# A change to a kernel

A Trainium2 kernel in raw Bass. Each change is traced through the code before it is run; then its result is given, and at the end why.

## The inputs

From the reference program:

~~~python
kernel_name = 'mk_prb_d4_jaxref_r8_2ae51d'
~~~

The reference program's inputs, by name, type and shape:

~~~text
L0_attn_x: float32 [16, 256, 128]
L0_attn_log_A: float32 [128, 64]
L0_attn_B_param: float32 [128, 64]
L0_attn_C_param: float32 [128, 64]
L0_attn_D_param: float32 [128]
L0_attn_log_dt: float32 [128]
L0_attn_ln_gamma: float32 [128]
L0_attn_ln_beta: float32 [128]
L0_attn_W_out: float32 [128, 128]
L0_attn_b_out: float32 [128]
L0_ffn_ln_scale: float32 [128]
L0_ffn_ln_bias: float32 [128]
L0_ffn_gate_w: float32 [8, 128]
L0_ffn_Wg: float32 [8, 128, 256]
L0_ffn_Wu: float32 [8, 128, 256]
L0_ffn_Wd: float32 [8, 256, 128]
L0_ffn_sWg: float32 [128, 256]
L0_ffn_sWu: float32 [128, 256]
L0_ffn_sWd: float32 [256, 128]
L1_attn_Wq: float32 [128, 128]
L1_attn_Wk: float32 [128, 128]
L1_attn_Wv: float32 [128, 128]
L1_attn_Wo: float32 [128, 128]
L1_attn_bo: float32 [128]
L1_ffn_w_gate: int32 [384, 128]
L1_ffn_w_up: int32 [384, 128]
L1_ffn_w_down: int32 [128, 384]
L2_attn_Wq: float32 [128, 128]
L2_attn_bq: float32 [128]
L2_attn_Wk: float32 [128, 128]
L2_attn_bk: float32 [128]
L2_attn_Wv: float32 [128, 128]
L2_attn_bv: float32 [128]
L2_attn_Wo: float32 [128, 128]
L2_attn_bo: float32 [128]
L2_ffn_w1_w: float32 [512, 128]
L2_ffn_w1_s: float32 [512]
L2_ffn_w2_w: float32 [512, 128]
L2_ffn_w2_s: float32 [512]
L2_ffn_h1_w: float32 [512, 512]
L2_ffn_h1_s: float32 [512]
L2_ffn_h2_w: float32 [512, 512]
L2_ffn_h2_s: float32 [512]
L2_ffn_w3_w: float32 [128, 512]
L2_ffn_w3_s: float32 [128]
L3_attn_Wq: float32 [128, 128]
L3_attn_Wk: float32 [128, 128]
L3_attn_Wv: float32 [128, 128]
L3_attn_Wo: float32 [128, 128]
L3_ffn_cn_w1: float32 [128, 128]
L3_ffn_cn_b1: float32 [128]
L3_ffn_cn_w2: float32 [128, 64]
L3_ffn_cn_b2: float32 [64]
L3_ffn_cn_w3: float32 [64, 32]
L3_ffn_cn_b3: float32 [32]
L3_ffn_cn_w4: float32 [32, 1]
L3_ffn_cn_b4: float32 [1]
L3_ffn_gc_w1: float32 [128, 64]
L3_ffn_gc_b1: float32 [64]
L3_ffn_gc_w2: float32 [64, 32]
L3_ffn_gc_b2: float32 [32]
L3_ffn_gc_w3: float32 [32, 1]
L3_ffn_gc_b3: float32 [1]
L3_ffn_adaptive_range: float32 [1]
~~~

## The kernel

This version passes the check below. Parts that the changes do not touch are left out, as marked.

~~~python
from contextlib import ExitStack
import concourse.bass as bass
from concourse import mybir
F32 = mybir.dt.float32
F16 = mybir.dt.float16
I32 = mybir.dt.int32
ALU = mybir.AluOpType
ACT = mybir.ActivationFunctionType
AX = mybir.AxisListType
P = 128
BATCH, SEQ, DM = 16, 256, 128
TILES = BATCH * SEQ // P
CHUNK = 512
NCH = BATCH * SEQ // CHUNK
TPC = CHUNK // P
NST = 64
NE = 8
INTER = 256
IT = INTER // P
HEADS, HD = 16, 8
NG = 4
EPS = 1e-5
ZEROS = 1024
MASKED = -60000.0
def sl(i, n):
    return bass.ds(i, n)
# ... lines 27 to 33 left out
    def sem(self, name):
        s = self.stage_sems.enter_context(self.nc.semaphore(name))
        self.used.append(s)
        return s
# ... lines 38 to 46 left out
    def sb(self, name, shape, dt=F32, ctx=None):
        return (ctx or self.ctx).enter_context(self.nc.sbuf_tensor(name, shape, dt))
# ... lines 49 to 51 left out
    z_ready, turned = k.sem(f"{tag}_z"), k.sem(f"{tag}_turned")
# ... lines 53 to 92 left out
XQ = 4
QT = TILES // XQ
PAIRS, N_EX = (NE + 1) * IT, NE + 1
CH = 8
STEPS = DM // CH
KD = 16
U32 = mybir.dt.uint32
TOKENS = BATCH * SEQ
ROW, SENT = DM + 16, DM + 2
BLOCKS = (2 * TOKENS + NE * (P - 1)) // P
# ... lines 103 to 112 stand in the diff
    w_hi = {n: sb(f"w_hi_{n}", [P, (NE + 1) * INTER], F16) for n in "gu"}
    w_lo = {n: sb(f"w_lo_{n}", [P, (NE + 1) * INTER], F16) for n in "gu"}
# ... lines 115 to 121 stand in the diff
    lags_i, lags = sb("lags_i", [P, 2, KD], I32), sb("lags", [P, 2, KD])
# ... lines 123 to 129 stand in the diff
    powers = powers_then_rows[:].rearrange("p (h c b) -> p h c b", h=2, b=KD)
    xg = powers_then_rows[:, 0:XR * TPC * SENT].rearrange("p (m b w) -> p m b w", m=XR, w=SENT)
# ... lines 132 to 135 left out
    v2, std2, s2 = sb("second_var", [P, TILES]), sb("second_std", [P, TILES]), sb("second_rstd", [P, TILES])
    gs, bias = sb("gate_scaled", [P, NE]), sb("gate_bias", [P, P])
    pr, first, second, tmp = (sb(f"gate_{n}", [P, TILES, NE]) for n in ("p", "first", "second", "tmp"))
    red, inv, top = sb("gate_red", [P, TILES]), sb("gate_inv", [P, TILES]), sb("gate_top", [P, 2, TILES])
    chosen = sb("gate_chosen", [P, TILES * NE], F16)
# ... lines 141 to 152 stand in the diff
    passed = scratch[0:1, 0:BLOCKS * NE].rearrange("p (b e) -> p b e", e=NE)
    sg, h = sb("ex_sg", [P, 2, CHUNK]), sb("ex_h_sb", [P, 3, IT, CHUNK])
    BLANK = BLOCKS * ROW // 4
    no_row = h[:].rearrange("p a b c -> p (a b c)")[:, 0:BLANK]
    ids, row_weight = sb("rows_back_to", [P, YR, TPC], U32), sb("rows_weight", [P, YR, TPC])
    xqh, xql = (xh[:, m * 2 * CHUNK:(m + 1) * 2 * CHUNK].rearrange("p (m t) -> p m t", m=2) for m in range(2))
    ysc = xl[:].bitcast(F32).rearrange("p (m b c) -> p m b c", m=YR, c=DM)
    st, mv, std, rstd = k.st, k.mv, k.std, k.rstd
# ... lines 161 to 163 left out
    ssm_in, gate_in, ln_in = k.sem("ssm_weights_in"), k.sem("gate_weights_in"), k.sem("ln_weights_in")
    gu_in = [k.sem(f"gate_up_in{m}") for m in range(2)]
    wds_in, wd_in, wout_in, rate_in, row_in = k.sem("shared_down_in"), k.sem("down_in"), k.sem("w_out_in"), k.sem("ssm_rate_in"), k.sem("ssm_row_in")
    const, ident_made, ids_set = k.sem("constants"), k.sem("ident_made"), k.sem("token_ids")
    stats_done, aggr_done, std_done = k.sem("n0_stats"), k.sem("n0_aggr"), k.sem("n0_std")
    rstd_done, z_ready, turned, xT_ready = k.sem("n0_rstd"), k.sem("n0_z"), k.sem("n0_turned"), k.sem("n0_xT")
    v2_done, std2_done, s2_done = k.sem("second_v"), k.sem("second_s"), k.sem("second_r")
# ... lines 171 to 173 left out
    k_stored, zero_set, rows_set = k.sem("ssm_stored"), k.sem("ssm_zeroed"), k.sem("stacked_rows_set")
# ... lines 175 to 177 left out
    slots_ready, map_ready = k.sem("slots_ready"), k.sem("map_ready")
    rows_blank, id_moved = k.sem("rows_blank"), k.sem("id_moved")
# ... lines 180 to 187 stand in the diff
    down_mm, acc_done = k.sem("ex_down"), k.sem("ex_acc")
    xg_in, q_turned = [k.sem(f"rows_in{m}") for m in range(XR)], k.sem("rows_turned")
# ... lines 190 to 196 stand in the diff
    lg = k.ps[:, LOGITS, 0:TILES * NE].rearrange("p (t e) -> p t e", e=NE)
    lg_parts = k.ps[:, LOGITS, 0:TILES * NE].rearrange("p (g c t e) -> p g c t e", g=2, c=4, e=NE)
    pick_rows = k.ident[:].rearrange("p (c f) -> p c f", f=32)[:, :, 0:NE]
# ... lines 200 to 204 left out
    def zt(t):
        return z[:, t, 0:DM]
# ... lines 207 to 214 stand in the diff
            xs = d["L0_attn_x"].rearrange("b (h p) d -> p (b h) d", p=P)
            def column(dst, src, sem):
                sp.dma_start(dst[:], src.rearrange("(p a) -> p a", a=1)).then_inc(sem, 16)
            def everywhere(dst, src, sem):
                sp.dma_start(dst[:], bass.AP(tensor=src.tensor, offset=src.offset, ap=[[0, P], [1, DM]])).then_inc(sem, 16)
            def load_x(q):
                sp.dma_start(k.x[:, q * QT:q * QT + QT, :], xs[:, q * QT:q * QT + QT, :]).then_inc(x_in[q], 16)
# ... lines 222 to 232 left out
            for n in "gu":
                sp.dma_start(wg[n][:, PARTS[0]], d["L0_ffn_sW" + n]).then_inc(gu_in[0], 16)
# ... lines 235 to 242 stand in the diff
                             d["L0_ffn_W" + n].rearrange("e p i -> p e i")).then_inc(gu_in[1], 16)
            for e in range(NE):
                sp.dma_start(wd[:, e * IT * DM:(e + 1) * IT * DM].rearrange("p (t d) -> p t d", t=IT),
                             d["L0_ffn_Wd"][e].rearrange("(t p) d -> p t d", p=P)).then_inc(wd_in, 16)
            sp.dma_start(w_out[:], d["W_outT"]).then_inc(wout_in, 16)
            sp.wait_ge(ids_set, 3)
            sp.dma_start(rows_in.rearrange("(p n) w -> p (n w)", p=P).rearrange("p (m w) -> p m w", m=4),
                         no_row.unsqueeze(1).to_broadcast([P, 4, BLANK])).then_inc(rows_blank, 16)
            sp.wait_ge(zero_set, 1)
            sp.dma_start(k.kpad[:, SEQ:KPAD], zero[:]).then_inc(k_stored, 16)
            sp.wait_ge(k_copied, 2)
            for j in range(4):
# ... lines 255 to 268 stand in the diff
                    sp.dma_start(yv[s, j], ysb[32 * j:32 * j + BATCH, s % 2]).then_inc(y_stored[s % 2], 16)
            def load_rows(q):
                if q >= XR:
                    sp.wait_ge(q_turned, q - XR + 1)
                    sp.wait_ge(ids_done, q - XR + 1)
# ... lines 274 to 284 stand in the diff
                if c >= 2:
                    sp.wait_ge(o_mm, c - 1)
                sp.dma_start(yc[:, c % 2].rearrange("d (b t) -> d b t", b=2),
                             k.yT[:, 2 * c:2 * c + 2, :]).then_inc(yc_in[c % 2], 16)
            load_y(0)
            for m in range(2):
# ... lines 291 to 328 stand in the diff
            pool.memset(k.ident16[:], 0.0).then_inc(const, 1)
            pool.memset(k.eps[:], EPS).then_inc(const, 1)
            pool.iota(lags_i[:, 0, :], pattern=[[-KD, KD]], base=SEQ - KD, channel_multiplier=0)
            pool.iota(lags_i[:, 1, :], pattern=[[-1, KD]], base=KD - 1, channel_multiplier=0).then_inc(const, 1)
            pool.iota(order_i[:], pattern=[[-1, NE]], base=NE, channel_multiplier=0).then_inc(const, 1)
            pool.wait_ge(const, 5)
            for m in (k.ident, k.ident16):
                pool.affine_select(out=m[:], in_=m[:], compare_op=ALU.not_equal, fill=1.0, base=0,
                                   pattern=[[-1, P]], channel_multiplier=1).then_inc(ident_made, 1)
# ... lines 338 to 340 left out
            pool.iota(marks_i[:, TILES:TILES + BLOCKS], pattern=[[1, BLOCKS]], base=0,
                      channel_multiplier=0).then_inc(ids_set, 1)
# ... lines 343 to 346 left out
            pool.tensor_copy(z[:, :, DM], marks_i[:, TILES + BLOCKS:]).then_inc(ids_set, 1)
            pool.memset(zero[:], 0.0).then_inc(zero_set, 1)
            pool.memset(z[:, :, SENT:], 0.0).then_inc(ids_set, 1)
            pool.memset(k.zero16[:], 0.0)
            pool.memset(ones16[:], 1.0).then_inc(const, 1)
            pool.memset(before[:], 1.0).then_inc(const, 1)
# ... lines 353 to 359 stand in the diff
                               base=0, pattern=[[0, 4], [-1, P]], channel_multiplier=1)
            pool.wait_ge(ids_set, 7)
            pool.wait_ge(z_ready, TILES)
            pool.wait_ge(rows_blank, 16)
            for n in range(2):
                pool.wait_ge(slots_ready, n + 1)
# ... lines 366 to 386 left out
        def _(act):
# ... lines 388 to 418 left out
            for c in range(NCH):
                at = slice(c * CHUNK, (c + 1) * CHUNK)
# ... lines 421 to 426 stand in the diff
                    act.wait_ge(h_ready, n - 1)
                act.activation(sg[:, n % 2, 0:cols], k.ps[:, GB[n % 2], 0:cols], ACT.Silu).then_inc(sg_ready, 1)
            act.wait_ge(k_mm, 1)
            for half in range(2):
                act.activation(kn[:, half, :], k.ps[:, KB[half], 0:SEQ], ACT.Copy).then_inc(k_copied, 1)
            def copy_y(s):
# ... lines 433 to 438 left out
                bank = k.ps[:, CB[m], :]
                back = bass.AP(tensor=bank.tensor, offset=bank.offset + SEQ - 1,
                               ap=[list(bank.ap[0]), [SEQ, 2], [-1, SEQ]])
                act.activation(ysb[:, m], back, ACT.Copy).then_inc(y_copied, 1)
            high_parts(1)
# ... lines 444 to 449 stand in the diff
                copy_y(s)
            def rows_high(q):
                cols = blocks(q) * P
                act.wait_ge(q_turned, q + 1)
                act.wait_ge(up_mm, (NCH + max(q - 1, 0)) * IT)
                act.activation(xqh[:, q % 2, 0:cols], k.ps[:, ROWS_B, 0:cols], ACT.Copy).then_inc(q_hi, 1)
            def copy_out(q):
# ... lines 457 to 459 left out
                for b in range(blocks(q)):
                    ins = act.activation(ysc[:, q % YR, b, :], k.ps[:, OB[q % 2], b * P:b * P + P], ACT.Copy,
                                         scale=row_weight[:, q % YR, b:b + 1])
                ins.then_inc(out_copied, 1)
            rows_high(0)
            for q in range(QUADS):
# ... lines 466 to 475 stand in the diff
                pe.wait_ge(step, 2)
                for half in range(2):
                    at = slice(64 * half, 64 * half + 64)
                    for n, a in enumerate((nr, cb)):
                        ins = pe.matmul(rates[at, n, :], a[at, :], k.ident[at, at], start=True, stop=True)
# ... lines 481 to 509 left out
            def kernel_sums():
# ... lines 511 to 520 left out
                for half in range(2):
                    for j in range(4):
                        o = k.ps[32 * j:32 * j + KD, KB[half], 0:SEQ].rearrange("p (c b) -> p c b", b=KD)[:, :, KD - 1]
                        row = (half * 4 + j) * KD
                        ins = pe.matmul(o, at_zero[:], d_row[:, row:row + KD], start=False, stop=True,
# ... lines 526 to 532 stand in the diff
                pe.matmul(totals, ones16[:, 0:P], chosen[:], start=True, stop=True, skip_group_check=True).then_inc(rank_mm, 1)
            def product(bank, n, it, c):
                at = slice(c * CHUNK, (c + 1) * CHUNK)
                own = slice(NE * INTER + it * P, NE * INTER + it * P + P)
                hi, lo = (part[n][:, own] for part in (w_hi, w_lo))
# ... lines 538 to 551 left out
            def down(g, own=None):
                if g >= NCH + 2:
                    pe.wait_ge(out_copied, g - NCH - 1)
                elif g >= 2:
                    pe.wait_ge(acc_done, g - 1)
                elif g == 1:
                    pe.wait_ge(slots_ready, 2)
# ... lines 559 to 589 stand in the diff
                ins.then_inc(o_mm, 1)
            turn_logits()
            kernel_sums()
            ranks()
            pe.wait_ge(w_lo_done, 2)
# ... lines 595 to 614 left out
            def quad(q, own, it):
                n = (NCH + q) * IT + it
                for name, bank, free, made in (("g", GB[n % 2], sg_ready, gate_mm), ("u", UB[n % 2], h_ready, up_mm)):
# ... lines 618 to 661 stand in the diff
            dve.memset(k.ps[:], 0.0)
            def statistics(q):
                dve.wait_ge(x_in[q], 16)
                for t in range(q * QT, q * QT + QT):
                    dve.bn_stats(st[:, t, :], k.x[:, t, :]).then_inc(stats_done, 1)
                dve.wait_ge(stats_done, q * QT + QT)
# ... lines 668 to 754 left out
            def slots():
# ... lines 756 to 772 left out
                for n, own in enumerate((first, second)):
                    link(dve.tensor_tensor(tmp[:], own[:], pos, ALU.mult))
                    link(dve.tensor_reduce(slot_f[:], tmp[:], AX.X, ALU.add))
                    dve.tensor_copy(slot[:, n, :], slot_f[:]).then_inc(slots_ready, 1)
                    dve.wait_ge(slots_ready, n + 1)
            def map_blocks():
# ... lines 779 to 794 stand in the diff
                    dve.wait_ge(rows_blank, 16)
                if g >= 3 and it == 0:
# ... lines 797 to 799 left out
                dve.tensor_tensor(h[:, g % 3, it, 0:cols], sg[:, n % 2, 0:cols], k.ps[:, UB[n % 2], 0:cols],
                                  ALU.mult).then_inc(h_ready, 1)
            def residual(c):
                at = slice(c * TPC, c * TPC + TPC)
# ... lines 804 to 811 stand in the diff
                dve.tensor_tensor(xc, xc, k.ps[:, OB[c % 2], :].rearrange("p (t c) -> p t c", c=P),
                                  ALU.add).then_inc(acc_done, 1)
            def add_out(c):
                dve.wait_ge(o_mm, c + 1)
                dve.wait_ge(x_plus, 2 * c + 2)
                xc = k.x[:, c * TPC:c * TPC + TPC, :]
                dve.tensor_tensor(xc, xc, k.ps[:, CB[1], :].rearrange("p (t c) -> p t c", c=P),
                                  ALU.add).then_inc(o_added, 1)
            def rows_low(q):
                cols = blocks(q) * P
                dve.wait_ge(q_hi, q + 1)
                if q >= YR:
                    dve.wait_ge(out_sent[q % YR], q // YR * TPC * 16)
                dve.tensor_tensor(xql[:, q % 2, 0:cols], k.ps[:, ROWS_B, 0:cols], xqh[:, q % 2, 0:cols],
# ... lines 826 to 838 stand in the diff
            def low_part(c):
                at = slice(c * CHUNK, (c + 1) * CHUNK)
# ... lines 841 to 846 left out
            pick(first, pr, top[:, 0, :])
            pick_second()
            gate_weights()
# ... lines 850 to 862 stand in the diff
                    map_blocks()
# ... lines 864 to 882 stand in the diff
    def __init__(self, k, tag, ctx):
        self.tag = tag
        self.qs, self.ks = k.stacked[tag]
# ... lines 886 to 888 left out
        self.hi = k.sb(f"{tag}_hi_sb", [P, HB, 2, CHUNK], F16, ctx=ctx)
        self.lo = k.sb(f"{tag}_lo_sb", [P, HB, 2, CHUNK], F16, ctx=ctx)
# ... lines 891 to 900 left out
def front(k, at, z_out, wq, wk, wv, aggregated):
    nc, tag = k.nc, at.tag
    aggr_done, std_done, rstd_done = k.sem(f"{tag}_aggr"), k.sem(f"{tag}_std"), k.sem(f"{tag}_rstd")
    z_ready, turned, xT_ready = k.sem(f"{tag}_z"), k.sem(f"{tag}_turned"), k.sem(f"{tag}_xT")
# ... lines 905 to 908 left out
    hi, lo, stored = at.hi, at.lo, at.stored
    with nc.Block() as block:
# ... lines 911 to 994 left out
        def _(sp):
# ... lines 996 to 999 left out
            def store(c):
                sp.wait_ge(lo_done, c * 2 + 2)
                for dst, n, high, low in ((at.qs, 0, slice(0, 2), 2), (at.ks, 1, slice(0, 3, 2), 1)):
# ... lines 1003 to 1005 left out
                    sp.dma_start(to[:, low, :], lo[:, c % HB, n, :]).then_inc(stored[c % HB], 16)
            for c in range(NCH):
                store(c)
                if c == 2:
                    sp.wait_ge(stored[0], 64)
# ... lines 1011 to 1017 stand in the diff
    s_in, v_set, blk_set = at.s_in, at.v_set, at.blk_set
# ... lines 1019 to 1024 left out
    t_in = [k.sem(f"{tag}_tin{m}") for m in range(2)]
# ... lines 1026 to 1029 left out
    with ExitStack() as st, nc.Block() as block:
# ... lines 1031 to 1052 left out
        def _(sp):
# ... lines 1054 to 1060 left out
            def load_k(batch):
                b, m = b_of(batch), batch[1]
                sp.wait_ge(t_mm, b * 12 + 1)
                src = at.of_batch(at.ks, b)
                sp.dma_start(kst[m][:], src).then_inc(t_in[m], 16)
            def load_q(batch):
                b, m = b_of(batch), batch[1]
                src = at.of_batch(at.qs, b)
# ... lines 1069 to 1071 left out
            def step(new, mid, old, done):
                if new is not None and not (isinstance(new[0], int) and new[0] == 0):
                    load_scores(new)
                if mid is not None:
                    b = b_of(mid)
                    load_k(mid)
                    sp.wait_ge(m_copied, b + 1)
                    sp.dma_start(at.qs[0:P:HD, 3, sl(b, 1), :].rearrange("c b t -> c (b t)"),
# ... lines 1080 to 1085 stand in the diff
                pool.tensor_tensor(k.x[:], k.x[:], bo[:].unsqueeze(1).to_broadcast([P, TILES, DM]),
                                   ALU.add).then_inc(bias_added, 1)
# ... lines 1088 to 1093 left out
            def keep_past(batch, g):
                b = b_of(batch)
                for n, blk in ((0, p0[:, g, :, 0:P]), (2, p1[:, g, :, :])):
                    pool.wait_ge(p_ready, 2 + b * 12 + g * 3 + n + 1)
                    pool.sem_inc(mask_turn, 1)
                    pool.affine_select(out=blk, in_=blk, compare_op=ALU.is_ge, fill=0.0, base=0,
                                       pattern=[[0, 4], [1, P]], channel_multiplier=-1).then_inc(p_masked, 1)
# ... lines 1101 to 1137 left out
            def values(batch, g):
                h, m = batch
                pe.wait_ge(p_ready, 2 + b_of(batch) * 12 + g * 3 + 3)
                pe.wait_ge(p_masked, b_of(batch) * 8 + g * 2 + 2)
                pe.wait_ge(cx_ready, b_of(batch) * NG + g + 2)
                for j in range(4):
                    o = k.ps[32 * j:32 * j + 32, PV_B, 0:SEQ]
                    pe.matmul(o, va[m][:, 0, 4 * g + j, :], p0[:, g, j, :], start=True, stop=False)
                    ins = pe.matmul(o[:, P:SEQ], va[m][:, 1, 4 * g + j, :], p1[:, g, j, :], start=False, stop=True)
                ins.then_inc(pv_mm, 1)
# ... lines 1148 to 1296 left out
    gate_mm, up_mm, sg_ready, h_ready = k.sem("f1_gate"), k.sem("f1_up"), k.sem("f1_silu"), k.sem("f1_h")
    down_mm, added, stats_done = k.sem("f1_down"), k.sem("f1_add"), k.sem("f1_stats")
# ... lines 1299 to 1384 left out
    prep, scaled = k.sem("l2_prep"), k.sem("l2_w3_and_bias")
# ... lines 1386 to 1388 left out
    a_mm, sg_ready, h_ready = k.sem("f2_a"), k.sem("f2_sg"), k.sem("f2_h")
    hi1_done, lo1_done = k.sem("f2_h1_hi"), k.sem("f2_h1_lo")
    b_mm, g1_done, hi2_done, lo2_done = k.sem("f2_b"), k.sem("f2_g1"), k.sem("f2_h2_hi"), k.sem("f2_h2_lo")
    c_mm, g2_done, d_mm, x_added = k.sem("f2_c"), k.sem("f2_g2"), k.sem("f2_d"), k.sem("f2_x")
    OUT_B, W_B = 4, (5, 6, 7)
    scale = 1.0 / float(HD) ** 0.5
# ... lines 1395 to 1497 left out
                    def silu(t):
                        act.wait_ge(a_mm, i * 8 + 2 * t + 1)
                        act.wait_ge(h_ready, i * 4 + t + 1)
                        act.activation(sg[:, t % 2, :], k.ps[:, t % 2, :], ACT.Silu,
                                       scale=w["s1"][:, t:t + 1]).then_inc(sg_ready, 1)
# ... lines 1503 to 1553 left out
                        dve.scalar_tensor_tensor(out=h1[:, t, :], in0=k.ps[:, 2 + t % 2, :], scalar=w["s2"][:, t:t + 1],
                                                 in1=sg[:, t % 2, :], op0=ALU.mult, op1=ALU.mult).then_inc(h_ready, 1)
# ... lines 1556 to 1626 left out
    for part, name in ((k.w_hi, "hi"), (k.w_lo, "lo")):
# ... lines 1628 to 1676 left out
GT = GC * TPC
def coupling(k, beta, z):
    nc, w = k.nc, k.w
    G = range(GROUPS)
# ... lines 1681 to 1685 left out
    out_ready, x_plus = [k.sem(f"c_out{g}") for g in G], [k.sem(f"c_xplus{g}") for g in G]
    x_final, stored = k.sem("c_x_final"), k.sem("out_stored")
    HT = GT // 2
# ... lines 1689 to 1832 left out
    k.beta, k.nbeta = k.sb("beta_b", [P, BATCH], ctx=c), k.sb("minus_beta", [P, BATCH], ctx=c)
    k.nalpha = k.sb("minus_alpha", [P, 1], ctx=c)
def layer3(k):
    w, beta = k.w, k.beta
# ... lines 1837 to 1845 left out
UPTO = 99
def layer1_weights(k, c, weight, everywhere):
# ... lines 1848 to 1853 left out
    weight(c, "f1_down", [P, KT1, DM], d["f1_downT"].rearrange("(t p) c -> p t c", p=P), I32)
def layer1(k, l2):
    w = k.w
    with ExitStack() as a:
# ... lines 1858 to 1864 stand in the diff
    with ExitStack() as ctx:
        k = Program(nc, ctx, dram, out)
        k.ps = ctx.enter_context(nc.psum_tensor("banks", [P, 8, 512], F32))
        k.x = k.sb("x_res", [P, TILES, DM])
        k.xT = k.sb("xnT", [P, BATCH * SEQ])
# ... lines 1870 to 1876 stand in the diff
        k.yT = nc.dram_tensor("conv_out", (DM, BATCH, SEQ), F32).ap()
        k.stacked = {tag: tuple(nc.dram_tensor(f"{tag}_{n}_stacked", (P, ROWS, BATCH, SEQ), F16).ap() for n in "qk")
                     for tag in ("at1", "at3")}
        k.w, k.loads, k.w_hi, k.w_lo = {}, [], {}, {}
        def weight(c, name, shape, src, dt=F32):
            k.w[name] = k.sb("w_" + name, shape, dt, ctx=c)
            k.loads.append((k.w[name][:], src))
        def column(c, name, src):
            weight(c, name, [P, 1], src.rearrange("(p a) -> p a", a=1))
        def everywhere(c, name, src):
            weight(c, name, [P, DM], bass.AP(tensor=src.tensor, offset=src.offset, ap=[[0, P], [1, DM]]))
        k.late = {}
        for layer, declare in ((1, lambda: layer1_weights(k, ctx, weight, everywhere)),
# ... lines 1890 to 1892 left out
            k.late[layer] = (ctx.enter_context(nc.semaphore(f"weights{layer}_arrived")), k.loads)
# ... lines 1894 to 1949 left out
~~~

## The check

Each version is built for the chip and then run in the instruction-level simulator with its race detector on. The run must end, and the outputs must be finite and agree with the reference within bounds. A version can fail by a data race, a semaphore race, a deadlock, NaN or inf, wrong values, a read of memory that it has not written, or a refusal by the build. The simulator fills memory that was never written with NaN and refuses most reads of bytes that still belong to an earlier tile.

## Change 1, to the kernel above

~~~diff
--- before.py
+++ after.py
@@ -103,10 +103,15 @@
 QUADS = -(-BLOCKS // TPC)
 NO_ROW = 2.0 * TOKENS
 XR, YR = 3, 4
-AHEAD = 6
+AHEAD = 3
+def set_stacked_rows(sp, k, tag, keys, done):
+    zeros = k.zero16[:, 0:SEQ].unsqueeze(1).to_broadcast([P, BATCH, SEQ])
+    sp.dma_start(k.stacked[tag][keys][:, 3], zeros).then_inc(done, 16)
+def set_stacked_ones(sp, k, tag, done):
+    ones = k.ones16[0:HEADS].unsqueeze(1).to_broadcast([HEADS, BATCH, SEQ])
+    sp.dma_start(k.stacked[tag][1][0:P:HD, 3], ones).then_inc(done, 16)
 def layer0(k, ctx):
     nc, d = k.nc, k.dram
-    k.late0 = [late for layer, late in k.late.items() if 0 < layer < UPTO]
     sb = lambda name, shape, dt=F32: k.sb(name, shape, dt, ctx=ctx)
     shared = sb("gate_up_then_toeplitz", [P, 2 * (NE + 1) * INTER])
     wg = {n: shared[:, m * (NE + 1) * INTER:(m + 1) * (NE + 1) * INTER] for m, n in enumerate("gu")}
@@ -115,7 +120,8 @@
     wd = sb("w_Wd", [P, (NE + 1) * IT * DM])
     w_out, gate = sb("w_W_out", [P, DM]), sb("w_gate", [P, NE])
     ffn_scale, ffn_bias, log_dt = (sb(f"w_{n}", [P, 1]) for n in ("ffn_scale", "ffn_bias", "log_dt"))
-    gamma, beta, b_out = (sb(f"w_{n}", [P, DM]) for n in ("gamma", "beta", "b_out"))
+    gamma, beta, b_out = sb("w_gamma", [P, 1]), sb("w_beta", [P, 1]), sb("w_b_out", [P, DM])
+    w_beta = sb("w_W_out_beta", [P, DM])
     log_A, B, C = (sb(f"w_{n}", [P, NST]) for n in ("log_A", "B", "C"))
     z = sb("xn_tok", [P, TILES, ROW])
     xh, xl = sb("ex_x_hi", [P, BATCH * SEQ], F16), sb("ex_x_lo", [P, BATCH * SEQ], F16)
@@ -123,7 +129,8 @@
     order_i, order = sb("order_i", [P, NE], I32), sb("order", [P, NE])
     marks_i, marks = sb("marks_i", [P, 2 * TILES + BLOCKS], I32), sb("marks", [P, TILES + BLOCKS])
     filled_levels, block_of = marks[:, 0:TILES], marks[:, TILES:TILES + BLOCKS]
-    before, ones16 = sb("tokens_ahead", [P, P], F16), sb("ones16", [P, SEQ], F16)
+    before, ones16 = sb("tokens_ahead", [P, P], F16), k.ones16
+    ones, anti = sb("ones", [P, P]), sb("anti_triangle", [P, P])
     dt, ea, nr, cb = sb("ssm_dt", [P, 1]), sb("ssm_ea", [P, NST]), sb("ssm_nr", [P, NST]), sb("ssm_cb", [P, NST])
     rate_T = sb("ssm_rate_T", [P, 2, P // 2])
     powers_then_rows = sb("ssm_powers", [P, 2 * (P // 2) * KD])
@@ -141,12 +148,14 @@
     weight = sb("gate_weight", [P, 2, TILES])
     slot_f, slot = sb("slot_f", [P, TILES]), sb("slot", [P, 2, TILES], U32)
     ends = sb("expert_ends", [P, 2, 4 + NE])
-    map_f, expert_map = sb("expert_map_f", [1, BLOCKS]), sb("expert_map", [1, BLOCKS], I32)
-    toe = shared[:, 0:2 * CH * SEQ].rearrange("p (m c t) -> p m c t", m=2, c=CH)
+    map_f, expert_map = sb("expert_map_f", [1, BLOCKS]), sb("expert_map", [1, BLOCKS, IT], I32)
+    toe = [a.rearrange("p (c t) -> p c t", c=CH) for a in (powers_then_rows[:], shared[:, 0:CH * SEQ],
+                                                          shared[:, CH * SEQ:2 * CH * SEQ])]
     yg = shared[:, 0:YR * 2 * CHUNK].rearrange("p (m k t c) -> p m k t c", m=YR, k=2, c=DM)
     ysb = sb("conv_ysb", [P, 2, 2, SEQ])
     yc = sb("conv_chunk", [P, 2, CHUNK])
     so_far = ysb[:].rearrange("p a b c -> p (a b c)")[:, 0:2 * 48 * NE].rearrange("p (m t e) -> p m t e", m=2, e=NE)
+    kernel_rows, sums, y_bias = (a[:].rearrange("p t e -> p (t e)") for a in (pr, tmp, second))
     scratch = yc[:].rearrange("p a b -> p (a b)")
     levels = scratch[:, 0:NE * TILES].rearrange("p (e j) -> p e j", e=NE)
     pos = scratch[:, NE * TILES:2 * NE * TILES].rearrange("p (t e) -> p t e", e=NE)
@@ -180,8 +189,10 @@
     rows_sent = [k.ctx.enter_context(nc.semaphore(f"rows_sent{m}")) for m in range(2)]
     x_plus, w_hi_done, w_lo_done = k.sem("x_plus"), k.sem("w_hi"), k.sem("w_lo")
     hi_done, lo_done = k.sem("ex_xh"), k.sem("ex_xl")
-    scaled, u_ready = k.sem("conv_scaled"), k.sem("conv_u")
-    t_in = [k.sem(f"conv_toeplitz{m}") for m in range(2)]
+    u_ready, x_copied = k.sem("conv_u"), k.sem("x_copied")
+    t_in = [k.sem(f"conv_toeplitz{m}") for m in range(3)]
+    rows_back, folded = k.sem("kernel_rows_back"), k.sem("W_out_folded")
+    sums_mm, sums_copied, bias_mm, bias_ready = k.sem("kernel_sums"), k.sem("kernel_sums_copied"), k.sem("beta_out"), k.sem("beta_out_ready")
     c_mm, y_copied, y_stored = k.sem("conv_mm"), k.sem("conv_y"), [k.sem(f"conv_stored{m}") for m in range(2)]
     yc_in, o_mm, o_added = [k.sem(f"out_in{m}") for m in range(2)], k.sem("out_mm"), k.sem("out_added")
     gate_mm, up_mm, sg_ready, h_ready = k.sem("ex_gate"), k.sem("ex_up"), k.sem("ex_silu"), k.sem("ex_h")
@@ -190,7 +201,7 @@
     q_hi, q_lo, ids_done = k.sem("rows_hi_done"), k.sem("rows_lo_done"), k.sem("rows_ids")
     out_copied = k.sem("expert_out_copied")
     out_sent = [k.ctx.enter_context(nc.semaphore(f"expert_out_sent{m}")) for m in range(YR)]
-    yg_in, sum_mm, combined = [k.sem(f"outs_in{m}") for m in range(YR)], k.sem("outs_summed"), k.sem("combined")
+    yg_in, sum_mm = [k.sem(f"outs_in{m}") for m in range(YR)], k.sem("outs_summed")
     GB, UB, OB, CB = (0, 1), (2, 3), (4, 5), (6, 7)
     LOGITS, RANKS, RATES, KB, RAW, ROWS_B = 4, 5, 3, (7, 6), (6, 7), 6
     PARTS = (slice(NE * INTER, N_EX * INTER), slice(0, NE * INTER))
@@ -207,8 +218,14 @@
     def blocks(q):
         return min(TPC, BLOCKS - q * TPC)
     def out_chunk(q):
-        c = q - 2
+        c = q - 3
         return c if 0 <= c < NCH else None
+    def toe_slot(s):
+        return s % 3 if s < STEPS - 1 else 1
+    def toe_loads(s):
+        return sum(toe_slot(n) == toe_slot(s) for n in range(s + 1))
+    def toe_before(s):
+        return max((n for n in range(s) if toe_slot(n) == toe_slot(s)), default=None)
     with nc.Block() as block:
         @block.sync
         def _(sp):
@@ -235,8 +252,8 @@
             sp.dma_start(wd[:, NE * IT * DM:].rearrange("p (t d) -> p t d", t=IT),
                          d["L0_ffn_sWd"].rearrange("(t p) d -> p t d", p=P)).then_inc(wds_in, 16)
             sp.dma_start(d_row[:], d["D_row"].rearrange("(a p) -> a p", a=1)).then_inc(row_in, 16)
-            everywhere(gamma, d["L0_attn_ln_gamma"], ln_in)
-            everywhere(beta, d["L0_attn_ln_beta"], ln_in)
+            column(gamma, d["L0_attn_ln_gamma"], ln_in)
+            column(beta, d["L0_attn_ln_beta"], ln_in)
             everywhere(b_out, d["L0_attn_b_out"], ln_in)
             for n in "gu":
                 sp.dma_start(wg[n][:, PARTS[1]].rearrange("p (e i) -> p e i", i=INTER),
@@ -255,14 +272,11 @@
                 dst = bass.AP(tensor=k.kpad.tensor, offset=j * KPAD, ap=[[KD, KD], [4 * KPAD, 2 * KD], [1, KD]])
                 sp.dma_start(dst, kn[32 * j:32 * j + KD].rearrange("p h (c b) -> p (h c) b", b=KD)).then_inc(k_stored, 16)
             sp.wait_ge(k_stored, 80)
-            sp.wait_ge(w_lo_done, 4)
             def toeplitz(s):
-                if s >= STEPS:
-                    return
-                if s >= 2:
-                    sp.wait_ge(c_mm, s - 1)
+                if toe_before(s) is not None:
+                    sp.wait_ge(c_mm, toe_before(s) + 1)
                 src = bass.AP(tensor=k.kpad.tensor, offset=s * CH * KPAD, ap=[[1, P], [KPAD, CH], [1, SEQ]])
-                sp.dma_start(toe[:, s % 2], src).then_inc(t_in[s % 2], 16)
+                sp.dma_start(toe[toe_slot(s)], src).then_inc(t_in[toe_slot(s)], 16)
             def store_y(s):
                 sp.wait_ge(y_copied, s + 1)
                 for j in range(4):
@@ -274,11 +288,18 @@
                 src = rows_in[q * CHUNK:q * CHUNK + blocks(q) * P, 0:SENT].rearrange("(b p) w -> p b w", p=P)
                 sp.dma_start(xg[:, q % XR, 0:blocks(q), :], src).then_inc(xg_in[q % XR], 16)
             toeplitz(0)
+            sp.wait_ge(w_lo_done, 4)
             toeplitz(1)
+            toeplitz(2)
+            sp.wait_ge(slots_ready, 2)
+            sp.dma_start(kernel_rows, k.kpad[:, 0:SEQ]).then_inc(rows_back, 16)
             for s in range(STEPS):
-                toeplitz(s + 2)
+                if s + 3 < STEPS - 1:
+                    toeplitz(s + 3)
+                if s == STEPS - 3:
+                    toeplitz(STEPS - 1)
                 store_y(s)
-            sp.wait_ge(map_ready, 1)
+            sp.wait_ge(map_ready, IT)
             for m in range(2):
                 sp.wait_ge(y_stored[m], STEPS // 2 * 64)
             def load_y(c):
@@ -291,38 +312,31 @@
                 sp.wait_ge(rows_sent[m], TILES * 16)
             for q in range(XR):
                 load_rows(q)
-            late = [(arrived, dst, from_dram) for arrived, weights in k.late0 for dst, from_dram in weights]
-            each_time = -(-len(late) // (QUADS - XR))
+            arrived, late = k.late[1]
             for q in range(QUADS):
                 c = out_chunk(q + 1)
                 if c:
                     load_y(c)
                 if q + XR < QUADS:
                     load_rows(q + XR)
-                for arrived, dst, from_dram in late[q * each_time:(q + 1) * each_time]:
+                for dst, from_dram in late[q:q + 1]:
                     sp.dma_start(dst, from_dram).then_inc(arrived, 16)
-                if q == 11:
-                    sp.wait_ge(zero_set, 2)
-                    zeros = k.zero16[:, 0:SEQ].unsqueeze(1).to_broadcast([P, BATCH, SEQ])
-                    ones = ones16[0:HEADS].unsqueeze(1).to_broadcast([HEADS, BATCH, SEQ])
-                    for stacks in k.stacked.values():
-                        for dst in stacks:
-                            sp.dma_start(dst[:, 3], zeros).then_inc(rows_set, 16)
-                    sp.wait_ge(rows_set, 64)
-                    for _, ks in k.stacked.values():
-                        sp.dma_start(ks[0:P:HD, 3], ones).then_inc(rows_set, 16)
+                if q in (9, 11):
+                    set_stacked_rows(sp, k, "at1", q == 11, rows_set)
+                if q == 14:
+                    sp.wait_ge(rows_set, 32)
+                    set_stacked_ones(sp, k, "at1", rows_set)
             for m in range(YR):
                 sp.wait_ge(out_sent[m], sum(blocks(q) for q in range(m, QUADS, YR)) * 16)
             for c in range(NCH):
                 if c >= YR:
-                    sp.wait_ge(combined, c - YR + 1)
+                    sp.wait_ge(sum_mm, c - YR + 1)
                 for n in range(2):
                     at = n * TOKENS + c * CHUNK
                     sp.dma_start(yg[:, c % YR, n], rows_out[at:at + CHUNK, :].rearrange("(t p) c -> p t c", p=P)
                                  ).then_inc(yg_in[c % YR], 16)
-            sp.wait_ge(rows_set, 96)
-            for arrived, weights in k.late0:
-                sp.wait_ge(arrived, 16 * len(weights))
+            sp.wait_ge(rows_set, 48)
+            sp.wait_ge(arrived, 16 * len(late))
         @block.gpsimd
         def _(pool):
             pool.memset(k.ident[:], 0.0).then_inc(const, 1)
@@ -353,7 +367,11 @@
             pool.memset(at_zero[:, 0:KD - 1], 0.0)
             pool.memset(at_zero[:, KD - 1:KD], 1.0).then_inc(zero_set, 1)
             pool.memset(k.mask_qk[:], 0.0).then_inc(const, 1)
-            pool.wait_ge(const, 10)
+            pool.memset(ones[:], 1.0)
+            pool.memset(anti[:], 1.0).then_inc(const, 1)
+            pool.wait_ge(const, 11)
+            pool.affine_select(out=anti[:], in_=anti[:], compare_op=ALU.is_ge, fill=0.0, base=1 - P,
+                               pattern=[[1, P]], channel_multiplier=1).then_inc(ident_made, 1)
             pool.affine_select(out=before[:], in_=before[:], compare_op=ALU.is_ge, fill=0.0, base=-1,
                                pattern=[[1, P]], channel_multiplier=-1).then_inc(ident_made, 1)
             pool.affine_select(out=k.mask_qk[:], in_=k.mask_qk[:], compare_op=ALU.is_ge, fill=MASKED,
@@ -421,6 +439,12 @@
                 act.activation(xh[:, at], k.xT[:, at], ACT.Copy).then_inc(hi_done, 1)
             act.wait_ge(chain, 4)
             act.activation(pr[:], pr[:], ACT.Exp).then_inc(exped, 1)
+            def second_norm(tiles):
+                for t in tiles:
+                    act.activation(u[t % 2][:, t // 2, :], zt(t), ACT.Copy, scale=s2[:, t:t + 1]).then_inc(u_ready, 1)
+            act.wait_ge(s2_done, 1)
+            act.wait_ge(z_ready, TILES)
+            second_norm(range(TILES // 2))
             def silu(n, cols=CHUNK):
                 act.wait_ge(gate_mm, n + 1)
                 if n >= 2:
@@ -444,6 +468,8 @@
             for c in range(NCH):
                 for it in range(IT):
                     silu(c * IT + it)
+                if c == 0:
+                    second_norm(range(TILES // 2, TILES))
                 if c >= 3:
                     copy_y(c - 3)
             for s in range(NCH - 3, STEPS):
@@ -466,10 +492,14 @@
                 silu((NCH + q) * IT, blocks(q) * P)
                 if q + 1 < QUADS:
                     rows_high(q + 1)
-                silu((NCH + q) * IT + 1, blocks(q) * P)
                 if q:
                     copy_out(q - 1)
+                silu((NCH + q) * IT + 1, blocks(q) * P)
             copy_out(QUADS - 1)
+            for c in range(NCH):
+                act.wait_ge(stats_done, TILES + c * TPC + TPC)
+                act.activation(k.x[:, c * TPC:c * TPC + TPC, :], k.ps[:, c, :].rearrange("p (t c) -> p t c", c=P),
+                               ACT.Copy).then_inc(x_copied, 1)
         @block.tensor
         def _(pe):
             def rate_turns():
@@ -526,7 +556,7 @@
                                         skip_group_check=True)
                 ins.then_inc(k_mm, 1)
             def ranks():
-                pe.wait_ge(ident_made, 3)
+                pe.wait_ge(ident_made, 4)
                 pe.wait_ge(chosen_set, 1)
                 pe.wait_ge(xT_ready, NCH)
                 pe.matmul(ahead, before[:], chosen[:], start=True, stop=True, skip_group_check=True)
@@ -559,31 +589,45 @@
                 pe.wait_ge(h_ready, (g + 1) * IT)
                 for t in range(TPC if own is None else len(own)):
                     for it in range(IT):
-                        at = (NE * INTER if own is None else own[t]) + it * DM
+                        at = NE * INTER + it * DM if own is None else own[t][it]
                         ins = pe.matmul(k.ps[:, OB[g % 2], t * P:t * P + P], h[:, g % 3, it, t * P:t * P + P],
                                         wd[:, sl(at, DM)], start=(it == 0), stop=(it == IT - 1), skip_group_check=True)
                 ins.then_inc(down_mm, 1)
             def convolve(s):
                 m, bank = s % 2, CB[s % 2]
                 if s == 0:
-                    pe.wait_ge(u_ready, 2 * XQ)
+                    pe.wait_ge(u_ready, TILES)
                     pe.wait_ge(k_copied, 2)
-                pe.wait_ge(t_in[m], s // 2 * 16 + 16)
+                pe.wait_ge(t_in[toe_slot(s)], toe_loads(s) * 16)
+                block_of = toe[toe_slot(s)]
                 if s >= 2:
                     pe.wait_ge(y_copied, s - 1)
                 for c in range(CH):
                     g, j = c // 4, c % 4
                     o = k.ps[32 * j:32 * j + BATCH, bank, g * SEQ:g * SEQ + SEQ]
-                    pe.matmul(o, u[0][:, :, s * CH + c], toe[:, m, c, :], start=True, stop=False, skip_group_check=True)
-                    ins = pe.matmul(o[:, 0:P], u[1][:, :, s * CH + c], toe[:, m, c, P:SEQ], start=False, stop=True,
+                    pe.matmul(o, u[0][:, :, s * CH + c], block_of[:, c, :], start=True, stop=False, skip_group_check=True)
+                    ins = pe.matmul(o[:, 0:P], u[1][:, :, s * CH + c], block_of[:, c, P:SEQ], start=False, stop=True,
                                     skip_group_check=True)
                 ins.then_inc(c_mm, 1)
+            def beta_sums():
+                pe.wait_ge(folded, 2)
+                pe.wait_ge(rows_back, 16)
+                pe.wait_ge(y_copied, STEPS)
+                for n in range(2):
+                    ins = pe.matmul(k.ps[:, CB[1], n * DM:n * DM + DM], kernel_rows[:, n * P:n * P + P], w_beta[:],
+                                    start=True, stop=True)
+                ins.then_inc(sums_mm, 1)
+            def beta_out():
+                pe.wait_ge(sums_copied, 1)
+                pe.matmul(k.ps[:, CB[1], 0:DM], anti[:], sums[:, DM:2 * DM], start=True, stop=True)
+                pe.matmul(k.ps[:, CB[1], DM:2 * DM], anti[:], sums[:, 0:DM], start=True, stop=False)
+                pe.matmul(k.ps[:, CB[1], DM:2 * DM], ones[:], sums[:, DM:2 * DM], start=False, stop=True).then_inc(bias_mm, 1)
             def project_out(c):
                 pe.wait_ge(yc_in[c % 2], c // 2 * 16 + 16)
                 if c:
                     pe.wait_ge(o_added, c)
                 else:
-                    pe.wait_ge(y_copied, STEPS)
+                    pe.wait_ge(bias_ready, 1)
                 for t in range(TPC):
                     ins = pe.matmul(k.ps[:, CB[1], t * P:t * P + P], yc[:, c % 2, t * P:t * P + P], w_out[:],
                                     start=True, stop=True)
@@ -618,44 +662,54 @@
                     pe.wait_ge(free, n - 1)
                     for b, e in enumerate(own):
                         o, x_hi, x_lo = k.ps[:, bank, b * P:b * P + P], xqh[:, q % 2, b * P:b * P + P], xql[:, q % 2, b * P:b * P + P]
-                        hi, lo = (part[name][:, sl(e + it * P, P)] for part in (w_hi, w_lo))
+                        hi, lo = (part[name][:, sl(e[it], P)] for part in (w_hi, w_lo))
                         pe.matmul(o, hi, x_hi, start=True, stop=False, skip_group_check=True)
                         pe.matmul(o, hi, x_lo, start=False, stop=False, skip_group_check=True)
                         ins = pe.matmul(o, lo, x_hi, start=False, stop=True, skip_group_check=True)
                     ins.then_inc(made, 1)
-            pe.wait_ge(map_ready, 1)
+            pe.wait_ge(map_ready, IT)
             pe.wait_ge(w_lo_done, 4)
             pe.wait_ge(wd_in, 16 * NE)
             last = None
             for q in range(QUADS):
                 if q % AHEAD == 0:
-                    _, first_columns = nc.values_load_multi_w_load_instructions(
-                        expert_map[0:1, q * TPC:min((q + AHEAD) * TPC, BLOCKS)], engines=(mybir.EngineType.PE,),
-                        min_val=0, max_val=NE * INTER,
-                        skip_runtime_bounds_check_because="a count of at most NE ends, times INTER")
-                own = first_columns[q % AHEAD * TPC:q % AHEAD * TPC + blocks(q)]
+                    _, columns = nc.values_load_multi_w_load_instructions(
+                        expert_map[0:1].rearrange("p b i -> p (b i)")[:, q * TPC * IT:min((q + AHEAD) * TPC, BLOCKS) * IT],
+                        engines=(mybir.EngineType.PE,), min_val=0, max_val=NE * INTER + P,
+                        skip_runtime_bounds_check_because="a count of at most NE ends, times INTER, and a half")
+                own = [columns[(q % AHEAD * TPC + b) * IT:(q % AHEAD * TPC + b + 1) * IT] for b in range(blocks(q))]
                 if q == 0:
                     turn_rows(0)
                 pe.wait_ge(q_lo, q + 1)
                 quad(q, own, 0)
                 if q + 1 < QUADS:
                     turn_rows(q + 1)
-                quad(q, own, 1)
                 if q:
                     down(NCH + q - 1, last)
+                quad(q, own, 1)
+                if q == 1:
+                    beta_sums()
+                if q == 2:
+                    beta_out()
                 if out_chunk(q) is not None:
-                    if out_chunk(q) == 0:
-                        pe.wait_ge(wout_in, 16)
                     project_out(out_chunk(q))
                 last = own
             down(NCH + QUADS - 1, last)
+            def x_so_far(c):
+                pe.matmul(k.ps[:, c, :], k.ident[:], k.x[:, c * TPC:c * TPC + TPC, :].rearrange("p t c -> p (t c)"),
+                          start=True, stop=False, skip_group_check=True)
+            pe.wait_ge(o_added, NCH)
+            pe.wait_ge(h_ready, (NCH + QUADS) * IT)
+            for c in (0, 1, 2, 3, 6, 7):
+                x_so_far(c)
+            pe.wait_ge(out_copied, QUADS)
+            for c in OB:
+                x_so_far(c)
             for c in range(NCH):
                 pe.wait_ge(yg_in[c % YR], c // YR * 32 + 32)
-                if c >= YR:
-                    pe.wait_ge(combined, c - YR + 1)
                 for n in range(2):
-                    ins = pe.matmul(k.ps[:, c % YR, :], k.ident[:], yg[:, c % YR, n].rearrange("p t c -> p (t c)"),
-                                    start=(n == 0), stop=(n == 1))
+                    ins = pe.matmul(k.ps[:, c, :], k.ident[:], yg[:, c % YR, n].rearrange("p t c -> p (t c)"),
+                                    start=False, stop=(n == 1), skip_group_check=True)
                 ins.then_inc(sum_mm, 1)
         @block.vector
         def _(dve):
@@ -779,16 +833,15 @@
                 link(dve.tensor_tensor(passed, block_of[0:1].unsqueeze(2).to_broadcast([1, BLOCKS, NE]),
                                        ends[0:1, 1, 4:].unsqueeze(1).to_broadcast([1, BLOCKS, NE]), ALU.is_ge))
                 link(dve.tensor_reduce(map_f[:], passed, AX.X, ALU.add))
-                dve.tensor_scalar(expert_map[:], map_f[:], float(INTER), None, ALU.mult).then_inc(map_ready, 1)
-            def second_norm(q):
-                for t in range(q * QT, q * QT + QT):
-                    dve.scalar_tensor_tensor(out=u[t % 2][:, t // 2, :], in0=zt(t), scalar=s2[:, t:t + 1], in1=gamma[:],
-                                             op0=ALU.mult, op1=ALU.mult).then_inc(scaled, 1)
-                dve.wait_ge(scaled, q * QT + QT)
-                at = slice(q * QT // 2, q * QT // 2 + QT // 2)
-                for half in range(2):
-                    dve.tensor_tensor(u[half][:, at, :], u[half][:, at, :],
-                                      beta[:].unsqueeze(1).to_broadcast([P, QT // 2, DM]), ALU.add).then_inc(u_ready, 1)
+                for it in range(IT):
+                    dve.tensor_scalar(expert_map[:, :, it], map_f[:], float(INTER), float(it * P), ALU.mult,
+                                      ALU.add).then_inc(map_ready, 1)
+            def fold():
+                dve.wait_ge(wout_in, 16)
+                dve.wait_ge(ln_in, 48)
+                dve.tensor_scalar(w_beta[:], w_out[:], beta[:, 0:1], None, ALU.mult).then_inc(folded, 1)
+                dve.wait_ge(folded, 1)
+                dve.tensor_scalar(w_out[:], w_out[:], gamma[:, 0:1], None, ALU.mult).then_inc(folded, 1)
             def gated(g, it, cols=CHUNK):
                 n = g * IT + it
                 if g == 0 and it == 0:
@@ -804,8 +857,8 @@
                 dve.wait_ge(acc_done, c + 1)
                 dve.tensor_tensor(k.x[:, at, :], k.x[:, at, :], z[:, at, 0:DM], ALU.add).then_inc(x_plus, 1)
                 dve.wait_ge(x_plus, 2 * c + 1)
-                dve.tensor_tensor(k.x[:, at, :], k.x[:, at, :], b_out[:].unsqueeze(1).to_broadcast([P, TPC, DM]),
-                                  ALU.add).then_inc(x_plus, 1)
+                both = k.x[:, at, :].rearrange("p (b h) d -> p b (h d)", h=2)
+                dve.tensor_tensor(both, both, y_bias.unsqueeze(1).to_broadcast([P, 2, 2 * DM]), ALU.add).then_inc(x_plus, 1)
             def add(c):
                 dve.wait_ge(down_mm, c + 1)
                 xc = k.x[:, c * TPC:c * TPC + TPC, :]
@@ -826,13 +879,19 @@
                                   ALU.subtract).then_inc(q_lo, 1)
                 dve.tensor_copy(row_weight[:, q % YR, 0:blocks(q)], xg[:, q % XR, 0:blocks(q), DM + 1])
                 dve.tensor_copy(ids[:, q % YR, 0:blocks(q)], xg[:, q % XR, 0:blocks(q), DM]).then_inc(ids_done, 1)
-            def combine(c):
-                xc = k.x[:, c * TPC:c * TPC + TPC, :]
+            def copy_sums():
+                dve.wait_ge(sums_mm, 1)
+                dve.tensor_copy(sums, k.ps[:, CB[1], 0:2 * DM]).then_inc(sums_copied, 1)
+            def bias_rows():
+                dve.wait_ge(bias_mm, 1)
+                dve.tensor_tensor(y_bias.rearrange("p (h d) -> p h d", h=2),
+                                  k.ps[:, CB[1], 0:2 * DM].rearrange("p (h d) -> p h d", h=2),
+                                  b_out[:].unsqueeze(1).to_broadcast([P, 2, DM]), ALU.add).then_inc(bias_ready, 1)
+                dve.wait_ge(bias_ready, 1)
+            def final_statistics(c):
                 dve.wait_ge(sum_mm, c + 1)
-                dve.tensor_tensor(xc, xc, k.ps[:, c % YR, :].rearrange("p (t c) -> p t c", c=P), ALU.add).then_inc(combined, 1)
-                dve.wait_ge(combined, c + 1)
                 for t in range(c * TPC, c * TPC + TPC):
-                    dve.bn_stats(st[:, t, :], k.x[:, t, :]).then_inc(stats_done, 1)
+                    dve.bn_stats(st[:, t, :], k.ps[:, c, t % TPC * P:t % TPC * P + P]).then_inc(stats_done, 1)
                 dve.wait_ge(stats_done, TILES + c * TPC + TPC)
                 for t in range(c * TPC, c * TPC + TPC):
                     dve.bn_aggr(mv[:, t, :], st[:, t, :])
@@ -850,13 +909,9 @@
             slots()
             low_part(1)
             low_parts(1)
-            dve.wait_ge(ln_in, 48)
-            second_norm(0)
             for c in range(NCH):
                 for it in range(IT):
                     gated(c, it)
-                if c + 1 < XQ:
-                    second_norm(c + 1)
                 if c + 2 < NCH:
                     low_part(c + 2)
                 if c == NCH - 2:
@@ -864,19 +919,22 @@
                 if c:
                     add(c - 1)
             add(NCH - 1)
-            for c in range(NCH):
-                residual(c)
+            fold()
             rows_low(0)
             for q in range(QUADS):
                 gated(NCH + q, 0, blocks(q) * P)
                 if q + 1 < QUADS:
                     rows_low(q + 1)
                 gated(NCH + q, 1, blocks(q) * P)
+                if q == 1:
+                    copy_sums()
+                if q == 2:
+                    bias_rows()
                 if out_chunk(q) is not None:
+                    residual(out_chunk(q))
                     add_out(out_chunk(q))
-            dve.wait_ge(o_added, NCH)
             for c in range(NCH):
-                combine(c)
+                final_statistics(c)
 ROWS = 4
 HB = 3
 class Heads:
@@ -1011,7 +1069,7 @@
                     for m in range(2):
                         at.load_scores(sp, m, m)
     k.free_retired()
-def attend(k, at, wo, bo):
+def attend(k, at, wo, bo, later=None):
     nc, tag = k.nc, at.tag
     scale = 1.0 / float(HD) ** 0.5
     BLK = [(0, 0), (1, 0), (1, 1)]
@@ -1080,6 +1138,8 @@
                                  mT[:]).then_inc(m_stored, 16)
                     load_q(mid)
             steps(sp, step)
+            if later is not None:
+                later(sp)
         @block.gpsimd
         def _(pool):
             if bo is not None:
@@ -1858,7 +1918,19 @@
         k.v = k.sb("v_all1", [P, TILES, DM], ctx=a)
         at = Heads(k, "at1", a)
         front(k, at, None, w["a1q"], w["a1k"], w["a1v"], True)
-        attend(k, at, w["a1o"], w["a1bo"])
+        rows_set = k.sem("stacked_rows_set3")
+        def later(sp):
+            for arrived, weights in (k.late[layer] for layer in (2, 3)):
+                for dst, from_dram in weights:
+                    sp.dma_start(dst, from_dram).then_inc(arrived, 16)
+            for keys in range(2):
+                set_stacked_rows(sp, k, "at3", keys, rows_set)
+            sp.wait_ge(rows_set, 32)
+            set_stacked_ones(sp, k, "at3", rows_set)
+            sp.wait_ge(rows_set, 48)
+            for arrived, weights in (k.late[layer] for layer in (2, 3)):
+                sp.wait_ge(arrived, 16 * len(weights))
+        attend(k, at, w["a1o"], w["a1bo"], later)
     layer2_parts(k, l2)
     ffn1(k)
 def build(nc, dram, out):
@@ -1870,7 +1942,7 @@
         k.ident, k.ident16 = k.sb("ident", [P, P]), k.sb("ident16", [P, P], F16)
         k.mask_qk = k.sb("mask_qk", [P, 4, P], F16)
         k.eps = k.sb("eps", [P, 1])
-        k.zero16 = k.sb("zero16", [P, ZEROS], F16)
+        k.zero16, k.ones16 = k.sb("zero16", [P, ZEROS], F16), k.sb("ones16", [P, SEQ], F16)
         k.st, k.mv = k.sb("ln_stats", [P, TILES, 6]), k.sb("ln_mv", [P, TILES, 2])
         k.std, k.rstd, k.z8 = k.sb("ln_std", [P, TILES]), k.sb("ln_rstd", [P, TILES]), k.sb("ln_z", [P, 8, DM])
         k.kpad = nc.dram_tensor("kernel_padded", (DM, KPAD), F32).ap()
~~~

### Trace

1. Hunks in order.
   - `AHEAD` 6→3, two helpers for stacked rows; `k.late0` gone.
   - `gamma`, `beta` become [P,1]; new `w_beta`, `ones`, `anti`; `ones16` moves to `k.ones16`.
   - `expert_map` gets an `IT` axis; `toe` becomes three slots, slot 0 in `powers_then_rows`; `kernel_rows`, `sums`, `y_bias` alias `pr`, `tmp`, `second`.
   - Semaphores added and dropped; `out_chunk` is q-3; `toe_slot`, `toe_loads`, `toe_before` are new.
   - SP: load order, `rows_back`, late weights of layer 1 only, at1 rows, `yg` gated by `sum_mm`.
   - Pool: `ones`, `anti`, const 11, an extra `ident_made`.
   - ACT: `second_norm`, `copy_out` earlier, final copies to `k.x`.
   - PE: beta sums in bank 7, map columns per half, `down` earlier, final sums in all 8 banks.
   - DVE: `fold`, bias, `residual` interleaved, statistics from PSUM.
   - attend: `later(sp)` loads layers 2 and 3 and sets the at3 rows.

2. Toeplitz slots. `CH*SEQ` = 2048 and `powers_then_rows` is 2*64*16 = 2048, so slot 0 fits exactly; slots 1 and 2 end at column 4096 of 4608. Uses: slot 0 takes s=0,3,6,9,12; slot 1 takes 1,4,7,10,13,15; slot 2 takes 2,5,8,11,14. Is each load counted? For s=15, `toe_loads` is 6, a wait of 96 on `t_in[1]`; at s=13 SP issues `toeplitz(15)` after `c_mm` 14. For s=3, c_mm must be 1. Every load of s=0..15 is issued once (s=0..11 issues 3..14). Each reload follows the PE read of the old block, and that PE step had waited for the old load.

3. Does slot 0 overwrite live powers? SP has waited `k_copied` 2, behind `k_mm`, and `k_stored` 80. Slots 1 and 2 remain behind `w_lo_done` 4. Does `xg` overwrite slot 0? `load_rows` comes after `store_y(15)`, whose wait is `y_copied` 16, behind all convolutions. Both ends are ordered.

4. Could the load order block SP? `toeplitz(s+3)` needs c_mm s+1; `convolve(s)` needs y_copied s-1, that is copies through s-2, whose stores SP has issued. `toeplitz(15)` needs convolve(13), which needs copies through 11. No cycle.

5. Aliases. TILES*NE = 256. `kernel_rows` is filled after `slots_ready` 2, when the last `tmp`/`second` use in `slots` is past; `pr` feeds the picks before that. `sums` and `y_bias` are written by DVE at q=1 and 2, later in the same queue. The printed part of `map_blocks` uses marks, `ends`, `passed` and `map_f`.

6. Algebra. `kpad[d,j]` holds lag 255-j. The n=1 product gives lags 127-p, n=0 lags 255-p. For time t<128 the condition is p+t ≥ 127, which `base=1 - P` with both steps +1 gives. For 128+t, `anti` on the n=0 half plus `ones` on the n=1 half gives all the lags. `w_beta` uses `w_out` before gamma scales it, ordered by `folded` 1. Tiles run b, then h, so `(b h) d -> b (h d)` matches `y_bias`. Gamma lies on the contraction partitions of `w_out`, beta likewise. The folding preserves values.

7. Bank 7. `beta_sums` waits `y_copied` 16, `folded` 2 and `rows_back` 16. `beta_out` waits `sums_copied`. By the PSUM page of the Trainium skill, a starting matmul clears bits for the whole bank; here the first 128 columns are already finished, and the second group starts and accumulates without another start between. `project_out(0)` waits `bias_ready`, after DVE read the bank.

8. Pool constants. Const was 10, and one increment is added, so 11. `ones` has no increment, but `anti`'s memset follows it and precedes the wait. `ident_made` is now ident, ident16, anti, before = 4; `ranks` waits 4, so PE sees `anti`, `ones` and `before`.

9. The removed `sp.wait_ge(zero_set, 2)`: is `zero16` still ordered before SP's row DMAs? SP waits `rows_sent[m]` at `TILES * 16`. Those sends are issued by Pool after its const 11 wait, and `ones16`'s increment follows the `zero16` memset. The chain reaches both buffers.

10. Map. QUADS is 18, BLOCKS 71. A load carries 3*4*2 = 24 values, as 6*4 did; the last one is 142-120 = 22. `own[t][it]` is e*256 + it*128, equal to the wd and weight column offsets; the maximum, 2176+128 = 2304, ends exactly at the buffer. The previous group's `last` keeps 8 values alive instead of 4 across a load, while expressions adding `it*P` vanish; no limit for this is shown. `map_ready` counts 2 and both printed waits ask 2.

11. Reordered quads. PE: quad(q,0), turn(q+1), down(q-1), quad(q,1). ACT: silu(q,0), rows_high(q+1), copy_out(q-1), silu(q,1). `down` needs h_ready (NCH+q)*2, made by DVE in its preceding trip. `rows_high(q+1)` needs up_mm (NCH+q)*2, from quad(q-1,1). DVE's rows_low(q+1) needs q_hi q+2, which precedes copy_out. No cycle. Output chunks: load_y(1) issues at SP q=3 and PE uses it at q=4; load_y(2) at SP q=4 waits o_mm 1, which PE makes at q=3.

12. ACT `second_norm`. 16 tiles, then 16 after c=0, total u_ready 32 = TILES, which convolve waits. `s2_done` and `z_ready` are waited. The allocation of `u` is in omitted lines; the earlier write of half of it by ACT shows no conflict in the printed ones.

13. Final sums. Banks 0-3 are free at h_ready 52, bank 6 after the last q_lo wait, bank 7 at o_added 8, banks 4 and 5 at out_copied 18. Each bank has one start over 512 columns, then two accumulations. DVE reads bank c after sum_mm c+1; ACT reads it after stats_done 32+4c+4, so those readers do not overlap in a bank. ACT's write to `k.x` follows PE's read by the same chain. `x_copied` has no waiter; the block's end orders it, as it must for the uncounted `bn_aggr` writes. `yg` reuse waits sum_mm c-2, after PE finished reading the slot.

14. Late loads. `late[q:q+1]` covers up to 18 entries; layer 1's list is mostly omitted, but its few declaring lines suggest fewer. at1 rows: q=9 and 11 give 32, q=14 adds 16, final wait 48. `rows_set` for at3 is created after `front`, so its `free_retired` cannot free it; zeros precede ones by a wait of 32, and all arrivals are waited before attend ends, ahead of `layer2_parts`.

15. Space: about 1.5 KiB of new tiles less about 1 KiB from gamma and beta, plus a doubled small map and longer life for `ones16`; growth is small. The riskiest new access is `toeplitz(0)` into the powers, closed by `sp.wait_ge(k_copied, 2)`. No fault follows from the printed lines; the forecast is that the version passes.

Verdict before the run: it passes the check (chance of passing: 79 in 100).

### Result

The version passed the check. It also gave the right result on a Trainium2 chip.

## Why change 1 passed

A near version failed with a data race:

~~~text
PsumBankConflict: PSUM bank conflict (core 0): Activation READ(banks) and the earlier DVE READ(banks) both use PSUM bank 0, partitions 0-31, and nothing orders them: the earlier instruction is DVE instruction #319 and engine Activation is only synchronized with DVE instructions through #315.
Prior Instruction I-6257 : DVE BNStats out=[dt.float32@ln_stats_set+18:[[192, 128], [1, 6]]] in=[dt.float32@banks_set+384:[[4096, 128], [1, 128]]]  update:S[n0_stats]++1
Current Instruction I-1265 : ACT Activation wait:S[outs_summed]>=1 out=[dt.float32@x_res_set:[[4096, 128], [1, 512]]] in=[dt.float32@banks_set:[[4096, 128], [1, 512]], 0, 1, 0] func=ActivationFunctionType.Copy  update:S[x_copied]++1
~~~

From that version to this one:

~~~diff
--- before.py
+++ after.py
@@ -498,5 +498,5 @@
             copy_out(QUADS - 1)
             for c in range(NCH):
-                act.wait_ge(sum_mm, c + 1)
+                act.wait_ge(stats_done, TILES + c * TPC + TPC)
                 act.activation(k.x[:, c * TPC:c * TPC + TPC, :], k.ps[:, c, :].rearrange("p (t c) -> p t c", c=P),
                                ACT.Copy).then_inc(x_copied, 1)
~~~

The likeliest break is the tail, where DVE and ACT both read every PSUM bank. DVE's `final_statistics(c)` runs four `bn_stats` on bank c, and ACT copies the same bank into `k.x`.

In the near version ACT waited on `sum_mm, c + 1`, the same event that releases DVE, so nothing ordered the two reads. The message names that pair: ACT I-1265 waiting `outs_summed` >= 1, against DVE I-6257, #319, which reads from element 384 of `banks`, the fourth tile of bank 0. ACT was synchronised with DVE only through #315.

The line that differs, `act.wait_ge(stats_done, TILES + c * TPC + TPC)`, is 32 + 4 = 36 for c = 0 and 64 for c = 7. These counts are reached only when the fourth `bn_stats` of bank c is done. DVE then moves to bank c + 1 while ACT reads bank c.

The rule comes from the message, and the Trainium skill's PSUM page agrees: two engines on one bank and quadrant collide, reads against reads included. This version passed in the simulator and on the chip; the near version's chip behaviour is not run.

The trace in hindsight. Step 13 decided it: it read `stats_done 32+4c+4` as the order between the two readers of a bank, which is exactly what the near version lacked. Step 15 named the load into the powers as riskiest; the near run shows the tail was an actual breaking point. Step 9 (that Pool issues the sends), step 12 (where `u` lies) and step 14 (the length of layer 1's list) rested partly on left-out lines. The pass settles these for the simulator, and the right result on the chip agrees.

To carry over. When a change lets a second engine read a PSUM bank that another engine also reads, check that one waits for the other's last read of that bank; a shared wait on the producer does not order the two readers against each other.
